# A change to a kernel

A Trainium2 kernel in raw Bass. Each change is traced through the code before it is run; then its result is given, and at the end why.

## The inputs

From the reference program:

~~~python
kernel_name = 'mk_prb_d2_jaxref_r8_b79b87'
~~~

The reference program's inputs, by name, type and shape:

~~~text
L0_attn_x: float32 [2, 2048, 256]
L0_attn_norm1_w: float32 [256]
L0_attn_wq: float32 [256, 128]
L0_attn_wk: float32 [256, 128]
L0_attn_wv: float32 [256, 256]
L0_attn_gk_w1: float32 [256, 16]
L0_attn_gk_w2: float32 [16, 128]
L0_attn_gk_b: float32 [128]
L0_attn_wg: float32 [256, 256]
L0_attn_gnorm_w: float32 [32]
L0_attn_wo: float32 [256, 256]
L0_attn_ffn_norm_w: float32 [256]
L0_attn_w_gate: float32 [256, 704]
L0_attn_w_up: float32 [256, 704]
L0_attn_w_down: float32 [704, 256]
L0_ffn_gate_w: float32 [14, 256]
L0_ffn_cls_w: float32 [14, 256]
L0_ffn_extra_scale: float32 [14]
L0_ffn_extra_bias: float32 [14]
L0_ffn_wg: float32 [14, 176, 256]
L0_ffn_wu: float32 [14, 176, 256]
L0_ffn_wd: float32 [14, 256, 176]
L0_ffn_sg: float32 [352, 256]
L0_ffn_su: float32 [352, 256]
L0_ffn_sd: float32 [256, 352]
L1_attn_norm_w: float32 [256]
L1_attn_in_proj_w: float32 [6448, 256]
L1_attn_conv_w: float32 [3072, 4]
L1_attn_conv_b: float32 [3072]
L1_attn_dt_bias: float32 [48]
L1_attn_A_log: float32 [48]
L1_attn_D_param: float32 [48]
L1_attn_inner_norm_w: float32 [3072]
L1_attn_out_proj_w: float32 [256, 3072]
L1_attn_conv_state: float32 [1, 3072, 3]
L1_attn_ssm_state: float32 [1, 48, 128, 64]
L1_ffn_router_w: float32 [256, 16]
L1_ffn_gate_w: float32 [16, 256, 96]
L1_ffn_up_w: float32 [16, 256, 96]
L1_ffn_down_w: float32 [16, 96, 256]
~~~

## The kernel

This version passes the check below. Parts that the changes do not touch are left out, as marked.

~~~python
from contextlib import ExitStack
import concourse.bass as bass
from concourse import mybir
F32 = mybir.dt.float32
F32R = mybir.dt.float32r
U32 = mybir.dt.uint32
I32 = mybir.dt.int32
ACT = mybir.ActivationFunctionType
ALU = mybir.AluOpType
AX = mybir.AxisListType
P = 128
B, T, D = 2, 2048, 256
# ... lines 13 to 15 left out
NJ = TS // P
# ... lines 17 to 23 left out
HM, PH, NST = 48, 64, 128
DI = HM * PH
NCT = DI // P
# ... lines 27 to 66 left out
def program(nc, xT, table, gla_w, gla_wo, wbc, moe0, ffn0, moe1, mamba, a_dram, outT):
    ctx = ExitStack()
    with ctx:
# ... lines 70 to 73 left out
        bank = ctx.enter_context(nc.psum_tensor("bank", [P, 8, TS], F32))
# ... lines 75 to 113 left out
        st = {n: sb(n, shape) for n, shape in (
# ... lines 115 to 118 left out
            ("w_tok", [P, B * T // P, HM]))}
# ... lines 120 to 127 left out
def places(dve, p, n0, E, NG, one, pick, comb, ranks, sums, tmp, past, numbers, count, found, base, out):
# ... lines 129 to 146 left out
    dve.tensor_tensor(below, upto, total, ALU.subtract).then_inc(p, 1)
    dve.tensor_scalar(parts.unsqueeze(2), eg(upto)[:, :, NG - 1:NG], 1.0 / P, (P - 0.5) / P, ALU.mult, ALU.add).then_inc(p, 1)
    made(8)
    dve.tensor_tensor(eg(sel), parts.unsqueeze(2).broadcast_to([P, E, NG]),
                      numbers[:, 1, 0:NG].unsqueeze(1).broadcast_to([P, E, NG]), ALU.is_ge).then_inc(p, 1)
    made(9)
    dve.tensor_reduce(blocks.unsqueeze(2), eg(sel), AX.X, ALU.add).then_inc(p, 1)
# ... lines 154 to 156 left out
    dve.tensor_tensor(first, upto_b, blocks, ALU.subtract).then_inc(p, 1)
    for i in range(2):
        dve.tensor_tensor(past[i], numbers[:, 1, i * HB:(i + 1) * HB].unsqueeze(2).broadcast_to([P, HB, E]),
                          upto_b.unsqueeze(1).broadcast_to([P, HB, E]), ALU.is_gt).then_inc(p, 1)
    made(14)
    dve.tensor_scalar(starts, first, float(P), base - 1.0, ALU.mult, ALU.add).then_inc(p, 1)
    for i in range(2):
        dve.tensor_reduce(numbers[:, 0, i * HB:(i + 1) * HB].unsqueeze(2), past[i], AX.X, ALU.add).then_inc(p, 1)
    dve.tensor_tensor(ge(pos), ge(ranks), eg(below).rearrange("p e g -> p g e"), ALU.add).then_inc(p, 1)
    dve.tensor_tensor(pick, pick, one, ALU.subtract).then_inc(p, 1)
    made(19)
    dve.tensor_scalar(out["expert"], numbers[:, 0], float(E - 1), 0.0, ALU.min, ALU.add).then_inc(p, 1)
    dve.tensor_tensor(ge(pos), ge(pos), starts.unsqueeze(1).broadcast_to([P, NG, E]), ALU.add).then_inc(p, 1)
# ... lines 170 to 175 left out
    dve.tensor_reduce(found[:, 0].unsqueeze(2), ge(sel), AX.X, ALU.add).then_inc(p, 1)
    dve.tensor_reduce(found[:, 1].unsqueeze(2), ge(total), AX.X, ALU.add).then_inc(p, 1)
    dve.tensor_reduce(out["weight"][:, 0].unsqueeze(2), ge(mask), AX.X, ALU.add).then_inc(p, 1)
    dve.tensor_reduce(out["weight"][:, 1].unsqueeze(2), ge(upto), AX.X, ALU.add).then_inc(p, 1)
# ... lines 180 to 183 left out
def layer0(nc, pool, bank, xT, gla_w, gla_wo, ffn0, m_dram, ffn_dram, wi_dram, wo_dram, acc_dram, moe0, moe1, down_drams, rows_dram,
# ... lines 185 to 191 left out
    with ExitStack() as own:
# ... lines 193 to 200 left out
        ph = Phase(nc, pool)
        with (nc.sbuf_tensor("gw_raw", [P, KD, 768], F32) as w_raw, nc.sbuf_tensor("gwo_raw", [P, KD, D], F32) as wo_raw,
# ... lines 203 to 211 left out
            def _(dve):
# ... lines 213 to 220 left out
                dve.tensor_tensor(w_lo[:], w_raw[:], w_hi[:].bitcast(F32), ALU.subtract)
                dve.tensor_tensor(wo_lo[:], wo_raw[:], wo_hi[:].bitcast(F32), ALU.subtract)
# ... lines 223 to 246 left out
        x_tok = xo[:].rearrange("p k t -> p (k t)").rearrange("p (j d) -> p j d", d=D)
# ... lines 248 to 254 left out
        ph = Phase(nc, pool)
# ... lines 256 to 258 left out
        def done(eng, name, g, per=1):
            if g >= 0:
                eng.wait_ge(ph[name], (g + 1) * per)
        def has(g):
            return 0 <= g < G
        def both(a):
            return a.unsqueeze(1).broadcast_to([P, KD, TS])
# ... lines 266 to 285 left out
        with nc.Block(no_gpsimd_drain=True) as block:
            @block.sync
            def _(sp):
                def fetch(n):
# ... lines 290 to 292 left out
                    elif n < NT:
                        parts = parts_of(n - NF)
                        R = len(parts)
# ... lines 296 to 321 left out
                def clear(a):
                    n = sorted_dram.shape[0] // G
                    rows = sorted_dram[a * n:(a + 1) * n].rearrange("(p r) d -> p r d", p=P)
                    sp.dma_start(rows, zeros[:].unsqueeze(1).broadcast_to([P, n // P, D])).then_inc(ph["cleared"], 16)
# ... lines 326 to 357 left out
                for k in BEATS:
# ... lines 359 to 361 left out
                    if has(a):
                        clear(a)
                        keep(split_of(k, 0))
                        done(sp, "x_tok", a)
                        sp.dma_start(rows_dram[a * TS:(a + 1) * TS].rearrange("(j p) d -> p j d", p=P), x_tok)\
# ... lines 367 to 400 left out
            def _(pe):
# ... lines 402 to 465 left out
                def token_rows(a):
# ... lines 467 to 473 left out
                    i.then_inc(ph["xt"], 1)
# ... lines 475 to 482 left out
                def values(a):
                    done(pe, "x_tok", a)
# ... lines 485 to 618 left out
            def _(act):
# ... lines 620 to 660 left out
                for k in BEATS:
# ... lines 662 to 681 left out
                    if has(a):
                        done(act, "xt", a)
                        done(act, "yms", a - 2)
                        act.activation(xo[:].rearrange("p k t -> p (k t)"),
                                       bank[:, 4:6, :].rearrange("p j d -> p (j d)"), ACT.Copy).then_inc(ph["x_tok"], 1)
# ... lines 687 to 765 left out
            def _(pl):
                def masked(c, n):
# ... lines 768 to 770 left out
                    pl.tensor_tensor(qb[:, n % 4], qe[:, n * CH:(n + 1) * CH].unsqueeze(1).broadcast_to([P, H0, CH]),
                                     col("headmask").unsqueeze(2).broadcast_to([P, H0, CH]), ALU.mult).then_inc(ph["qb"], 1)
# ... lines 773 to 782 left out
                def low(n):
# ... lines 784 to 786 left out
                    pl.tensor_tensor(s_out[:, MLP:2 * MLP], s_raw[:, 0:MLP], s_out[:, 0:MLP].bitcast(F32), ALU.subtract).then_inc(ph["low"], 1)
# ... lines 788 to 823 left out
            def _(dve):
# ... lines 825 to 834 left out
                def core(c, j):
# ... lines 836 to 839 left out
                    dve.tensor_tensor(am[:], bank[:, 6, :].rearrange("p (h c) -> p h c", h=H0),
                                      col("causal64").unsqueeze(1).broadcast_to([P, H0, CH]), ALU.mult).then_inc(ph["am"], 1)
# ... lines 842 to 848 left out
                def first_norm(a):
# ... lines 850 to 858 left out
                    done(dve, "xt", a - 3)
# ... lines 860 to 862 left out
                def first_low(a):
# ... lines 864 to 866 left out
                    dve.tensor_tensor(h_lo[:], h[:], h_hi[:].bitcast(F32), ALU.subtract).then_inc(ph["h_lo"], 1)
# ... lines 868 to 872 left out
                def second_low(f):
                    done(dve, "f_hi", f)
                    done(dve, "fu", (f - 1) * NT + NF - 1)
                    dve.tensor_tensor(f_lo[:], y[:], f_hi[:].bitcast(F32), ALU.subtract).then_inc(ph["f_lo"], 1)
                def wide(t):
                    return t.broadcast_to([P, NJ, E0])
                def route(a):
# ... lines 880 to 892 left out
                    dve.tensor_tensor(rt["sh"][:, :, 0:E0], rt["bi"][:, :, 0:E0], wide(rt["m"][:, :, 0:1]), ALU.subtract)\
                        .then_inc(ph["shifted"], 1)
                def choose(a):
# ... lines 896 to 903 left out
                    dve.tensor_tensor(rt["bi"][:, :, 0:E0], rt["pr"][:, :, 0:E0],
                                      col("bias0").unsqueeze(1).broadcast_to([P, NJ, E0]), ALU.add).then_inc(ph["biased"], 1)
                    dve.tensor_tensor(rt["sh"][:, :, 0:E0], rt["pr"][:, :, 0:E0],
                                      col("scale0").unsqueeze(1).broadcast_to([P, NJ, E0]), ALU.mult).then_inc(ph["scaled"], 1)
# ... lines 908 to 916 left out
                    io = col("iota")[:, 0:E0].unsqueeze(1).broadcast_to([P, NJ, E0])
# ... lines 918 to 949 left out
                def decay_sum(a):
                    done(dve, "l1", a)
                    done(dve, "minz", a)
                    dve.tensor_tensor(g_m[:], g_m[:], g_l[:], ALU.subtract).then_inc(ph["gs"], 1)
# ... lines 954 to 960 left out
                    dve.tensor_tensor(rest[:].rearrange("p (c t) -> p c t", c=NC0),
                                      c3[:, :, CH - 1:CH].broadcast_to([P, NC0, CH]), c3, ALU.subtract).then_inc(ph["rest"], 1)
# ... lines 963 to 971 left out
                def out_low(c):
                    done(dve, "og_hi", c)
                    done(dve, "gla_ps", c - 1)
                    dve.tensor_tensor(og_lo[:], xo[:], og_hi[:].bitcast(F32), ALU.subtract).then_inc(ph["og_lo"], 1)
# ... lines 976 to 993 left out
                def hidden_low(f, t):
# ... lines 995 to 997 left out
                    dve.tensor_tensor(u_lo[:, n % 2], su[:, n % 2], u_hi[:, n % 2].bitcast(F32), ALU.subtract).then_inc(ph["u_lo"], 1)
# ... lines 999 to 1004 left out
                def centre(a):
                    done(dve, "mean", a)
                    dve.tensor_tensor(xc[:], x[:], both(bank[:, 2, :]), ALU.subtract).then_inc(ph["xc"], 1)
# ... lines 1008 to 1013 left out
                for k in BEATS:
# ... lines 1015 to 1051 left out
                    for t in range(2, NT):
                        if has(f):
                            hidden(f, t)
                        if t == 4 and has(f):
                            done(dve, "s_hi", f)
                            dve.tensor_tensor(h_lo[:], xn[:, f % 3], h_hi[:].bitcast(F32), ALU.subtract).then_inc(ph["s_lo"], 1)
# ... lines 1058 to 1077 left out
def experts(nc, pool, bank, moe0, down_dram, sorted_dram, out_dram, disp, swdge, col):
# ... lines 1079 to 1081 left out
    with ExitStack() as own:
# ... lines 1083 to 1087 left out
        with ExitStack() as setup:
# ... lines 1089 to 1096 left out
            with nc.Block(no_gpsimd_drain=True) as block:
# ... lines 1098 to 1119 left out
                def _(dve):
                    for i in range(NI):
                        dve.wait_ge(ph["high"], 2 * (i + 1))
                        for k in range(KD):
                            dve.tensor_tensor(columns(gu_lo, i, k), tile_of(i, k), columns(gu_hi, i, k).bitcast(F32), ALU.subtract)\
                                .then_inc(ph["low"], 1)
                        if i in (4, 8):
                            h = i // 8
                            dve.wait_ge(ph["down_high"], h + 1)
                            dve.tensor_tensor(wd_lo[:, :, h, :], wd_raw[:, h], wd_hi[:, :, h, :].bitcast(F32), ALU.subtract)
            ph.clear()
        with ExitStack() as blocks:
# ... lines 1132 to 1137 left out
            XT, UG, HT, OUT = 0, 2, 4, 6
            ph = Phase(nc, pool)
            def done(eng, name, n):
                if n >= 0:
                    eng.wait_ge(ph[name], n + 1)
            def has(n):
                return 0 <= n < NB
# ... lines 1145 to 1147 left out
            with nc.Block(no_gpsimd_drain=True) as block:
                @block.sync
                def _(sp):
                    for k in range(-2 - RX, NB + 3):
                        n = k + 2 + RX
                        if has(n):
                            done(sp, "xt", n - RX)
# ... lines 1155 to 1166 left out
                def _(pe):
                    expert, EL = {}, 4
                    def turn(n):
                        pe.wait_ge(ph[f"x{n % RX}"], (n // RX + 1) * 16)
                        done(pe, "x_lo", n - 2)
                        for k in range(KD):
                            i = pe.transpose(bank[:, XT + n % 2, k * P:(k + 1) * P], x[:, n % RX, k * P:(k + 1) * P], col("ident"))
                        i.then_inc(ph["xt"], 1)
# ... lines 1175 to 1220 left out
                def _(act):
                    def high(n):
                        done(act, "xt", n)
                        done(act, "gu", n - 2)
                        act.activation(x_hi[:, n % 2].rearrange("p k t -> p (k t)"), bank[:, XT + n % 2, 0:D], ACT.Copy)\
# ... lines 1226 to 1250 left out
                def _(dve):
                    def low(n):
                        done(dve, "x_hi", n)
                        dve.tensor_tensor(x_lo[:, n % 2].rearrange("p k t -> p (k t)"), bank[:, XT + n % 2, 0:D],
                                          x_hi[:, n % 2].rearrange("p k t -> p (k t)").bitcast(F32), ALU.subtract).then_inc(ph["x_lo"], 1)
# ... lines 1256 to 1262 left out
                    def hidden_low(n):
                        done(dve, "h_hi", n)
                        dve.scalar_tensor_tensor(h_lo[:, n % 2].rearrange("p q t -> p (q t)"), bank[0:HH, HT + n % 2, 0:D], 0.5,
                                                 h_hi[:, n % 2].rearrange("p q t -> p (q t)").bitcast(F32), ALU.mult, ALU.subtract)\
# ... lines 1267 to 1275 left out
def front(nc, pool, bank, wbc, acc_dram, rows_out, sorted_dram, f_dram, a_drams, ea_drams, dec_dram, disp, disp1, swdge,
# ... lines 1277 to 1279 left out
    with ExitStack() as own:
# ... lines 1281 to 1285 left out
        ph = Phase(nc, pool)
        with nc.sbuf_tensor("fr_bc_raw", [P, KD, D], F32) as w_raw, nc.Block(no_gpsimd_drain=True) as block:
# ... lines 1288 to 1295 left out
            def _(dve):
# ... lines 1297 to 1303 left out
                dve.tensor_tensor(w_lo[:], w_raw[:], w_hi[:].bitcast(F32), ALU.subtract)
# ... lines 1305 to 1321 left out
        ph = Phase(nc, pool)
        def done(eng, name, g, per=1):
            if g >= 0:
                eng.wait_ge(ph[name], (g + 1) * per)
        def has(g):
            return 0 <= g < G
        def at(g):
            return g // NS, slice(g % NS * TS, (g % NS + 1) * TS)
        def both(t):
            return t.unsqueeze(1).broadcast_to([P, KD, TS])
        def groups(g):
            return slice(g * NJ, (g + 1) * NJ)
        def wide(t):
            return t.broadcast_to([P, NJ, NE])
# ... lines 1336 to 1339 left out
        with nc.Block(no_gpsimd_drain=True) as block:
            @block.sync
            def _(sp):
# ... lines 1343 to 1349 left out
                for i in range(4):
                    sp.dma_start(sorted_dram[i * n:(i + 1) * n].rearrange("(p r) d -> p r d", p=P),
                                 zeros[:].unsqueeze(1).broadcast_to([P, n // P, D])).then_inc(ph["cleared"], 16)
# ... lines 1353 to 1375 left out
            def _(pe):
                def rows_turned(a):
                    done(pe, "x_tok", a - 3)
# ... lines 1379 to 1419 left out
                def token_rows(c):
# ... lines 1421 to 1425 left out
                    i.then_inc(ph["xt"], 1)
# ... lines 1427 to 1478 left out
            def _(act):
                for k in BEATS:
# ... lines 1481 to 1513 left out
                    if has(c - 1):
                        done(act, "at_ps", c - 1)
                        for m, n in ((0, "a_tok"), (1, "w_tok")):
# ... lines 1517 to 1532 left out
                    if has(c):
                        done(act, "xt", c)
                        act.activation(x_all[:, groups(c), :].rearrange("p (q j) d -> p q (j d)", q=2), bank[:, 0:2, :], ACT.Copy)\
                            .then_inc(ph["x_tok"], 1)
# ... lines 1537 to 1546 left out
            def _(pl):
# ... lines 1548 to 1558 left out
                for k in BEATS:
# ... lines 1560 to 1566 left out
                    if k in SCATTER:
                        done(pl, "place", 0, PLACE_OPS)
                        done(pl, "cleared", 3, 16)
                        done(pl, "x_tok", NS - 1)
# ... lines 1571 to 1578 left out
            def _(dve):
                for k in BEATS:
# ... lines 1581 to 1587 left out
                    if has(c):
# ... lines 1589 to 1600 left out
                        dve.tensor_tensor(corr, ez, d, ALU.subtract).then_inc(ph["c"], 1)
                        done(dve, "rmax", c)
                        dve.tensor_tensor(rt["sh"][:], rt["lg"][:], wide(rt["m"][:, :, 0:1]), ALU.subtract).then_inc(ph["shifted"], 1)
# ... lines 1604 to 1607 left out
                    if has(b):
                        done(dve, "rstd", b)
                        done(dve, "base", b - 2)
                        done(dve, "xt", b - 2)
# ... lines 1612 to 1618 left out
                    if has(a):
# ... lines 1620 to 1622 left out
                        dve.tensor_tensor(xc[:], acc[:, a % RA], both(bank[:, 2, :]), ALU.subtract).then_inc(ph["xc"], 1)
                    if has(c):
# ... lines 1625 to 1653 left out
                        dve.tensor_tensor(rest.rearrange("p (j t) -> p j t", j=NJ),
                                          a3[:, :, P - 1:P].broadcast_to([HM, NJ, P]), a3, ALU.subtract).then_inc(ph["rest"], 1)
                    if has(b):
                        done(dve, "f_hi", b)
                        done(dve, "bc_ps", b - 1)
                        dve.tensor_tensor(f_lo[:], hm[:], f_hi[:].bitcast(F32), ALU.subtract).then_inc(ph["f_lo"], 1)
                    if has(c):
# ... lines 1661 to 1669 left out
                        io = col("iota")[:, 0:NE].unsqueeze(1).broadcast_to([P, NJ, NE])
# ... lines 1671 to 1680 left out
                        dve.tensor_tensor(st["cb"][:, js, :], bank[:, 4, :].rearrange("p (j t) -> p j t", j=NJ),
                                          col("causal128").unsqueeze(1).broadcast_to([P, NJ, P]), ALU.mult).then_inc(ph["cb"], 1)
# ... lines 1683 to 1695 left out
def experts1(nc, pool, bank, moe1, down_dram, sorted_dram, rows_out, acc_dram, disp1, swdge, x_all, col):
# ... lines 1697 to 1699 left out
    N = B * NB1
    NG = NS * NJ
    with ExitStack() as own:
# ... lines 1703 to 1707 left out
        with ExitStack() as setup:
# ... lines 1709 to 1721 left out
            with nc.Block(no_gpsimd_drain=True) as block:
# ... lines 1723 to 1744 left out
                def _(dve):
                    for i in range(NI):
                        if i in (0, RG // 2):
                            h = i // (RG // 2)
                            dve.wait_ge(ph["down_high"], h + 1)
                            dve.tensor_tensor(wd_lo[:, half(h)], wd_raw[:, half(h)], wd_hi[:, half(h)].bitcast(F32), ALU.subtract)\
                                .then_inc(ph["down_low"], 1)
                        dve.wait_ge(ph["high"], 2 * (i + 1))
                        for k in range(KD):
                            dve.tensor_tensor(columns(gu_lo, i, k), tile_of(i, k), columns(gu_hi, i, k).bitcast(F32), ALU.subtract)
# ... lines 1755 to 1764 left out
        IN, UG, HT, OUT, SUM = 0, 2, 4, 5, 6
        ph = Phase(nc, pool)
        def done(eng, name, n, per=1):
            if n >= 0:
                eng.wait_ge(ph[name], (n + 1) * per)
        def has(n):
            return 0 <= n < N
# ... lines 1772 to 1776 left out
        BEATS = range(-2, N + 3)
# ... lines 1778 to 1783 left out
        with nc.Block(no_gpsimd_drain=True) as block:
            @block.sync
            def _(sp):
# ... lines 1787 to 1798 left out
                for k in range(-2 - RX, N + 3):
                    n = k + 2 + RX
                    if has(n):
                        if n == NB1:
                            sent(sp, 1)
                        done(sp, "xt", n - RX)
# ... lines 1805 to 1820 left out
            def _(pe):
                expert, EL = {}, 4
                def turn(n):
# ... lines 1824 to 1827 left out
                    i.then_inc(ph["xt"], 1)
# ... lines 1829 to 1861 left out
                for k in BEATS:
# ... lines 1863 to 1866 left out
                    if has(k + 1) and (k + 1) % EL == 0:
                        n = min(EL, N - k - 1)
# ... lines 1869 to 1881 left out
            def _(act):
                def high(n):
                    done(act, "xt", n)
# ... lines 1885 to 1946 left out
            def _(dve):
                def low(n):
                    done(dve, "x_hi", n)
                    dve.tensor_tensor(x_lo[:, n % 2].rearrange("p k t -> p (k t)"), bank[:, IN + n % 2, 0:D],
                                      x_hi[:, n % 2].rearrange("p k t -> p (k t)").bitcast(F32), ALU.subtract).then_inc(ph["x_lo"], 1)
# ... lines 1952 to 1958 left out
                def hidden_low(n):
                    done(dve, "h_hi", n)
                    dve.scalar_tensor_tensor(h_lo[:, n % 2], bank[0:HH, HT, 0:P], 0.5, h_hi[:, n % 2].bitcast(F32),
                                             ALU.mult, ALU.subtract).then_inc(ph["h_lo"], 1)
# ... lines 1963 to 1995 left out
def ssm(nc, pool, bank, m_dram, wi_dram, wo_dram, a_drams, ea_drams, dec_dram, acc_dram, f_dram, outT, st, vec_dram, swdge, col):
    with ExitStack() as own:
        def sb(name, shape, dt=F32):
            return own.enter_context(nc.sbuf_tensor(name, shape, dt))
        b_tok, c_feat, cb, a_tok, w_tok = (st[n] for n in ("b_tok", "c_feat", "cb", "a_tok", "w_tok"))
        G = B * NS
        N, R, HALF = G * NCT, 3, NCT // 2
# ... lines 2003 to 2016 left out
        x_tok, xd = sb("x_tok", [P, NJ, P]), sb("xd", [P, NJ, P])
# ... lines 2018 to 2020 left out
        yz = sb("yz", [P, 2, TS])
        y_hi, y_lo = sb("y_hi", [P, TS], F32R), sb("y_lo", [P, TS], F32R)
# ... lines 2023 to 2025 left out
        X, Z, XT, INTRA, INTER, UPD, OUT = 1, 0, 2, 3, 4, 5, 6
        ph = Phase(nc, pool)
        def done(eng, name, g, per=1):
            if g >= 0:
                eng.wait_ge(ph[name], (g + 1) * per)
        def landed(eng, name, g, per=16):
            eng.wait_ge(ph[f"{name}{g % R}"], (g // R + 1) * per)
        def has(g):
            return 0 <= g < N
# ... lines 2035 to 2040 left out
        BEATS = range(N + 6)
        LAST = NCT - 1
        with nc.Block(no_gpsimd_drain=True) as block:
            @block.sync
            def _(sp):
# ... lines 2046 to 2053 left out
                def since_start(g):
                    done(sp, "t1", g - R)
                    t, s = g % NCT, g // NCT
                    for h in range(2):
                        src = ea_drams[s // NS][2 * t + h:2 * t + h + 1, step(s)].rearrange("o t -> (o t)")
                        sp.dma_start(ea[h * PH:(h + 1) * PH, g % R], src.partition_broadcast(PH)).then_inc(ph[f"ea{g % R}"], 16)
# ... lines 2060 to 2075 left out
                def start():
                    done(sp, "state", (NS - 1) * NCT - 1, NJ)
                    done(sp, "inter", (NS - 1) * NCT - 1)
                    sp.dma_start(chain[:, 0], m_dram[:, :, MP_ST:MP_W].rearrange("t p c -> p t c")).then_inc(ph["init"], 16)
                sp.wait_ge(swdge["vec"], 16)
                sp.dma_start(vec[:], vec_dram).then_inc(ph["vec"], 16)
                inputs(0)
                weights_in(0)
                log_decay(0)
                weights_in(1)
                log_decay(1)
                since_start(0)
                decays(0)
                sp.dma_start(chain[:, 0], m_dram[:, :, MP_ST:MP_W].rearrange("t p c -> p t c")).then_inc(ph["init"], 16)
                for k in range(0, N + 1):
                    if has(k + 2):
                        weights_in(k + 2)
                        log_decay(k + 2)
                    if has(k + 1):
                        since_start(k + 1)
                    if has(k - 1):
                        weights_out(k - 1)
                    s, t = k // NCT, k % NCT
                    if t == 4 and s + 1 < G:
                        inputs(s + 1)
                        decays(s + 1)
                    if t == 8 and 0 < s:
                        keep(s - 1)
                    if t == 8 and has(k):
                        sums(s)
                    if k == (NS - 1) * NCT + 4:
                        start()
                keep(G - 1)
                done(sp, "kept", G - 1, 16)
            @block.tensor
            def _(pe):
                def project(g, dst, m, name):
                    s = g // NCT
                    if g % NCT == 0:
                        pe.wait_ge(ph[f"f{s % 2}"], (s // 2 + 1) * 32)
                    for k in range(KD):
                        a = (2 * k + m) * P
                        i = mm3(pe, bank[:, dst, :], (wi[:, g % R, a:a + P], wi[:, g % R, MP_IN + a:MP_IN + a + P]),
                                (f[:, s % 2, 0, k, :], f[:, s % 2, 1, k, :]), k == 0, k == KD - 1)
                    i.then_inc(ph[name], 1)
                def scores(g):
                    done(pe, "x_tok", g)
                    done(pe, "t2", g - 1)
                    for j in range(NJ):
                        if j % 2 == 0:
                            done(pe, "mm", g * 2 + j // 2)
                        for h in range(2):
                            i = pe.matmul(bank[h * PH:(h + 1) * PH, INTRA, chunk(j)], x_tok[:, j, h * PH:(h + 1) * PH],
                                          mm[:, h, chunk(j)], start=True, stop=True)
                    i.then_inc(ph["intra"], 1)
                def update(g):
                    done(pe, "xd", g)
                    done(pe, "state", g - 1, NJ)
                    for j in range(NJ):
                        i = pe.matmul(bank[:, UPD, chunk(j)], b_tok[:, g // NCT * NJ + j, :], xd[:, j, :],
                                      start=True, stop=True)
                    i.then_inc(ph["u"], 1)
                def from_state(g):
                    done(pe, "state", g, NJ)
                    done(pe, "t1", g - 1)
                    for j in range(NJ):
                        a = g // NCT * TS + j * P
                        i = pe.matmul(bank[:, INTER, chunk(j)], before(g, j), c_feat[:, a:a + P], start=True, stop=True)
                    i.then_inc(ph["inter"], 1)
                def project_out(g):
                    t, s = g % NCT, g // NCT
                    done(pe, "y_lo", g)
                    landed(pe, "wo", g)
                    if t == 0:
                        done(pe, "evac", s - 1)
                    for m in range(KD):
                        a = m * P
                        i = mm3(pe, bank[:, OUT + m, :], (wo[:, g % R, a:a + P], wo[:, g % R, MP_OUT + a:MP_OUT + a + P]),
                                (y_hi[:], y_lo[:]), t == 0, t == LAST)
                    i.then_inc(ph["out"], 1)
# ... lines 2156 to 2166 stand in the diff
                    for j in range(NJ):
                        i = pe.transpose(bank[:, XT, chunk(j)], xs[:, g % 2, chunk(j)], col("ident"))
                    i.then_inc(ph["xt"], 1)
                for k in BEATS:
                    if has(k):
                        landed(pe, "wi", k)
                        done(pe, "tap", k - 1, NR)
                        project(k, X, 1, "xp")
                        done(pe, "zs", k - 1)
                        project(k, Z, 0, "zp")
                    if has(k - 1):
                        scores(k - 1)
                        update(k - 1)
                    if k - 2 in (0, NS * NCT):
                        pe.wait_ge(ph["init"], 16 * (k // (NS * NCT) + 1))
                    if has(k - 2):
                        from_state(k - 2)
                    e = k - 4
                    if has(e) and e % NCT == LAST:
                        mean_square(e // NCT)
                    if has(k - 4):
                        project_out(k - 4)
                    if has(k):
                        turn(k)
            @block.scalar
            def _(act):
                def convolve(g):
                    s, t = g // NCT, g % NCT
                    done(act, "xp", g)
                    act.wait_ge(ph["edge"], 2 * s + (t >= HALF) + 1)
                    if s < G - 1:
                        act.activation(halo[:, t, :], bank[:, X, TS - 3:TS], ACT.Copy).then_inc(ph["halo"], 1)
                    done(act, "xs", g - 1)
                    act.activation(cv[:, 3:TS], bank[:, X, 3:TS], ACT.Identity, bias=taps[:, t, 4:5], scale=taps[:, t, 3:4])\
                        .then_inc(ph["c0"], 1)
                def gate(g):
                    done(act, "zp", g)
                    done(act, "zs", g - 1)
                    act.activation(tz[:], bank[:, Z, :], ACT.Tanh, scale=0.5).then_inc(ph["tz"], 1)
                def differences(g, h):
                    s, t = g // NCT, g % NCT
                    if h == 0:
                        landed(act, "wide", g)
                        done(act, "mm", g - 1, 2)
                    for j in range(NJ):
                        i = act.activation(mt[:, h, chunk(j)], a_wide[:, g % R, h, chunk(j)], ACT.Relu,
                                           bias=a_tok[:, s * NJ + j, 2 * t + h:2 * t + h + 1], scale=-1.0)
                    if h:
                        i.then_inc(ph["arg"], 1)
# ... lines 2216 to 2221 stand in the diff
                    done(act, "y2", g - 1)
                    act.activation(ys[:], y[:], ACT.Square).then_inc(ph["ys"], 1)
                def decays(g):
                    done(act, "arg", g)
                    for q in range(2):
                        ts = slice(q * TS // 2, (q + 1) * TS // 2)
                        act.activation(mt[:, :, ts], mt[:, :, ts], ACT.Exp, scale=-1.0).then_inc(ph["ex"], 1)
                def output_high(g):
                    done(act, "yz", g)
                    done(act, "out", g - 1)
                    act.activation(y_hi[:], yz[:, g % 2], ACT.Copy).then_inc(ph["y_hi"], 1)
# ... lines 2233 to 2239 stand in the diff
                    done(act, "evac", s - 1)
                    act.activation(yr[:], bank[:, XT, :], ACT.Ln, bias=col("eps5")).then_inc(ph["yr_ln"], 1)
                    done(act, "yr_ln", s)
                    act.activation(yr[:], yr[:], ACT.Exp, scale=-0.5).then_inc(ph["yr"], 1)
                act.wait_ge(ph["vec"], 16)
                act.activation(taps[:], vec[:, :, 0:5], ACT.Copy, scale=0.5).then_inc(ph["taps"], 1)
                act.wait_ge(ph["taps"], 1)
                for k in BEATS:
                    if has(k):
                        convolve(k)
                    if has(k - 4):
                        output_high(k - 4)
                    if has(k):
                        gate(k)
                        differences(k, 0)
                        tanh(k)
                    if has(k - 3):
                        square(k - 3)
                    if has(k):
                        differences(k, 1)
                    e = k - 4
                    if has(e) and e % NCT == LAST:
                        inverse_norm(e // NCT)
                    if has(k):
                        decays(k)
                        tokens(k)
            @block.gpsimd
            def _(pl):
                def decayed(g):
                    s = g // NCT
                    done(pl, "intra", g - 1)
                    for q in range(2):
                        done(pl, "ex", g * 2 + q)
# ... lines 2273 to 2286 stand in the diff
                    done(pl, "ys", g - 1)
                    done(pl, "yz", g - 1)
                    pl.tensor_tensor(y[:], t1[:], t2[:, g % 2], ALU.add).then_inc(ph["y"], 1)
                    done(pl, "y", g)
                    done(pl, "zs", g)
                    done(pl, "y_lo", g - 2)
                    pl.tensor_tensor(yz[:, g % 2], y[:], zs[:, g % NS], ALU.mult).then_inc(ph["yz"], 1)
                def squares(g):
                    s, t = g // NCT, g % NCT
                    done(pl, "ys", g)
                    done(pl, "y2", g - 1)
                    if t == 0:
                        done(pl, "yms", s - 1)
                        pl.tensor_copy(y2[:], ys[:]).then_inc(ph["y2"], 1)
                    else:
                        pl.tensor_tensor(y2[:], y2[:], ys[:], ALU.add).then_inc(ph["y2"], 1)
                def edge(s, half, i):
                    ts = slice(half * HALF, (half + 1) * HALF)
                    n = 6 * (2 * s + half)
                    src = halo[:, ts, :] if s % NS else vec[:, ts, 8:11]
                    def tap(k, width):
                        return taps[:, ts, k:k + 1].broadcast_to([P, HALF, width])
                    if i == 0 and s % NS:
                        done(pl, "halo", (s - 1) * NCT + half * HALF + HALF - 1)
                    if i < 3:
                        o = (first, first1, first2)[i]
                        pl.tensor_tensor(o[:, ts, :], src[:, :, i:3], tap(i, 3 - i), ALU.mult).then_inc(ph["edge_op"], 1)
                    else:
                        pl.wait_ge(ph["edge_op"], n + i)
                    if i == 3:
                        pl.tensor_tensor(first[:, ts, 0:2], first[:, ts, 0:2], first1[:, ts, :], ALU.add).then_inc(ph["edge_op"], 1)
                    if i == 4:
                        pl.tensor_tensor(first[:, ts, 0:1], first[:, ts, 0:1], first2[:, ts, :], ALU.add).then_inc(ph["edge_op"], 1)
                    if i == 5:
                        pl.tensor_tensor(first[:, ts, :], first[:, ts, :], tap(4, 3), ALU.add).then_inc(ph["edge_op"], 1)
                        pl.wait_ge(ph["edge_op"], n + 6)
                        pl.sem_inc(ph["edge"], 1)
                pl.wait_ge(ph["taps"], 1)
                for i in range(12):
                    edge(0, i // 6, i % 6)
# ... lines 2327 to 2333 stand in the diff
                    s, t = k // NCT, k % NCT
                    if 0 <= t - HALF - 1 < 6 and s + 1 < G:
                        edge(s + 1, 0, t - HALF - 1)
                    if 0 <= t - 1 < 6 and 0 < s < G:
                        edge(s, 1, t - 1)
            @block.vector
            def _(dve):
                def convolve(g):
                    s, t = g // NCT, g % NCT
                    done(dve, "c0", g)
                    dve.wait_ge(ph["edge"], 2 * s + (t >= HALF) + 1)
                    dve.scalar_tensor_tensor(cv[:, 0:3], bank[:, X, 0:3], taps[:, t, 3:4], first[:, t, :],
                                             ALU.mult, ALU.add).then_inc(ph["tap"], 1)
                    for k in range(NR - 1):
                        if k:
                            dve.wait_ge(ph["tap"], g * NR + k + 1)
                        a = NR - 1 - k
                        dve.scalar_tensor_tensor(cv[:, a:TS], bank[:, X, 0:TS - a], taps[:, t, k:k + 1], cv[:, a:TS],
                                                 ALU.mult, ALU.add).then_inc(ph["tap"], 1)
                def gate(g):
                    done(dve, "tz", g)
                    done(dve, "yz", g - NS)
                    dve.scalar_tensor_tensor(zs[:, g % NS], tz[:], 1.0, bank[:, Z, :], ALU.add, ALU.mult).then_inc(ph["zs"], 1)
                def silu(g):
                    done(dve, "th", g)
                    done(dve, "t2", g - 2)
                    dve.scalar_tensor_tensor(xs[:, g % 2], bank[:, XT, :], 1.0, cv[:], ALU.add, ALU.mult).then_inc(ph["xs"], 1)
                def scan(g):
                    s, t = g // NCT, g % NCT
                    done(dve, "u", g)
                    if t == 0:
                        dve.wait_ge(ph[f"dec{s % 2}"], (s // 2 + 1) * 16)
                    done(dve, "inter", g - 2)
                    if g >= NCT:
                        done(dve, "state", g - NCT, NJ)
                    if g in (0, NS * NCT):
                        dve.wait_ge(ph["init"], 16 * (g // (NS * NCT) + 1))
                    for j in range(NJ):
                        if j:
                            dve.wait_ge(ph["state"], g * NJ + j)
                        after = part[:, g % 2, j, :] if j < NJ - 1 else chain[:, (s + 1) % 2, t, :]
                        if j == NJ - 1 and s % NS == NS - 1:
                            dve.sem_inc(ph["state"], 1)
                            break
                        for h in range(2):
                            hs = slice(h * PH, (h + 1) * PH)
                            d = (2 * t + h) * NJ + j
                            i = dve.scalar_tensor_tensor(after[:, hs], before(g, j)[:, hs], dec[:, s % 2, d:d + 1],
                                                         bank[:, UPD, j * P + h * PH:j * P + (h + 1) * PH], ALU.mult, ALU.add)
                        i.then_inc(ph["state"], 1)
                def own_tokens(g):
                    done(dve, "intra", g)
                    done(dve, "y", g - 2)
                    dve.scalar_tensor_tensor(t2[:, g % 2], xs[:, g % 2], vec[:, g % NCT, 5:6], bank[:, INTRA, :],
                                             ALU.mult, ALU.add).then_inc(ph["t2"], 1)
                def state_part(g):
                    done(dve, "inter", g)
# ... lines 2391 to 2400 stand in the diff
                    o = bank[:, OUT:OUT + KD, :]
                    dve.tensor_tensor(o, o, yr[:].unsqueeze(1).broadcast_to([P, KD, TS]), ALU.mult).then_inc(ph["scaled"], 1)
                    done(dve, "scaled", s)
                    done(dve, "acc", s, 16)
                    dve.tensor_tensor(acc[:], o, acc[:], ALU.add).then_inc(ph["evac"], 1)
                dve.wait_ge(ph["taps"], 1)
                for k in BEATS:
# ... lines 2408 to 2418 stand in the diff
                        scan(k - 1)
                        own_tokens(k - 1)
                    if has(k - 2):
                        state_part(k - 2)
        ph.clear()
def kernel(**inputs):
    import numpy as np
    import concourse.bacc as bacc
    from concourse.bass_utils import run_bass_kernel_spmd as run
    w = {n: np.asarray(a) for n, a in inputs.items()}
    def feat(a):
        return a.reshape(KD, P, -1).transpose(1, 0, 2)
    x = w["L0_attn_x"]
    arrays = {"xT": x.transpose(0, 2, 1).reshape(B, KD, P, T).transpose(0, 2, 1, 3)}
    tab = np.zeros((P, TABLE_W), np.float32)
    def put(name, a):
        a = np.asarray(a, np.float32)
        a0, _ = _cols[name]
        a = a.reshape(a.shape[0], -1)
        tab[0:a.shape[0], a0:a0 + a.shape[1]] = a
    p, f = np.arange(P)[:, None], np.arange(TS)[None, :]
    put("ident", np.eye(P))
    put("mean", np.full((P, P), 1.0 / D))
    put("mean32", (p // HV == f[:, :P] // HV) / float(HV))
    put("mean_di", np.full((P, P), 1.0 / DI))
    put("scan64", np.broadcast_to(f % CH != 0, (P, TS)))
    put("scan128", np.broadcast_to(f % P != 0, (P, TS)))
    put("causal64", p % CH <= f[:, :CH])
    put("causal128", p <= f[:, :P])
    put("headmask", p // HK == f[:, :H0])
    put("bdmask", p // HK == f[:, :D] // HV)
    put("iota", np.broadcast_to(f[:, :NE], (P, NE)))
    put("bias0", np.broadcast_to(w["L0_ffn_extra_bias"], (P, E0)))
    put("scale0", np.broadcast_to(w["L0_ffn_extra_scale"], (P, E0)))
    put("norm1", feat(w["L0_attn_norm1_w"]))
    put("ffn_norm", feat(w["L0_attn_ffn_norm_w"]))
    put("norm_m", feat(w["L1_attn_norm_w"]))
    put("eps6", np.full((P, 1), 1e-6))
    put("eps5", np.full((P, 1), 1e-5))
    put("gk_b", w["L0_attn_gk_b"][:, None])
    put("gnorm", np.tile(w["L0_attn_gnorm_w"], P // HV)[:, None])
    put("dt_bias", w["L1_attn_dt_bias"][:, None])
    put("A_log", w["L1_attn_A_log"][:, None])
    put("router0", feat(np.concatenate([w["L0_ffn_cls_w"].T, w["L0_ffn_gate_w"].T], 1)))
    put("router1", feat(w["L1_ffn_router_w"]))
    put("gk1", feat(w["L0_attn_gk_w1"]))
    put("gk2", w["L0_attn_gk_w2"])
    win = w["L1_attn_in_proj_w"]
    put("wdt", feat(win[2 * DI + 2 * NST:].T))
    arrays["table"] = tab
    arrays["gla_w"] = feat(np.concatenate([w["L0_attn_wq"], w["L0_attn_wk"], w["L0_attn_wg"], w["L0_attn_wv"]], 1))
    arrays["gla_wo"] = feat(w["L0_attn_wo"])
    arrays["wbc"] = feat(win[2 * DI:2 * DI + 2 * NST].T)
    def hidden_tiles(gate, up, down):
        n = gate.shape[0] // P
        gu = np.stack([gate, up]).reshape(2, n, P, KD, P).transpose(1, 4, 3, 0, 2).reshape(n, P, -1)
        return np.concatenate([gu, down.reshape(n, P, D)], 2)
    def by_expert(a):
        return a.reshape(NE, -1, 8, D).transpose(1, 0, 2, 3).reshape(-1, D)
    def padded(a):
        n = -a.shape[0] % (2 * P)
        return np.concatenate([a, np.zeros((n, D), a.dtype)])
    arrays["ffn0"] = hidden_tiles(padded(w["L0_attn_w_gate"].T), padded(w["L0_attn_w_up"].T), padded(w["L0_attn_w_down"]))
    parts = []
    for routed, shared, down in (("wg", "sg", False), ("wu", "su", False), ("wd", "sd", True)):
        r, s = w["L0_ffn_" + routed], w["L0_ffn_" + shared]
        if down:
            r, s = r.transpose(0, 2, 1), s.T
        parts.append(by_expert(np.concatenate([r, s.reshape(NE - E0, -1, D)])))
    arrays["moe0"] = hidden_tiles(*parts)
    arrays["moe1"] = hidden_tiles(by_expert(w["L1_ffn_gate_w"].transpose(0, 2, 1)),
                                  by_expert(w["L1_ffn_up_w"].transpose(0, 2, 1)), by_expert(w["L1_ffn_down_w"]))
    zx = win[:2 * DI].reshape(2, NCT, P, KD, P).transpose(1, 4, 3, 0, 2).reshape(NCT, P, -1)
    vec = np.zeros((NCT, P, 8), np.float32)
    vec[:, :, 0:4] = w["L1_attn_conv_w"].reshape(NCT, P, NR)
    vec[:, :, 4] = w["L1_attn_conv_b"].reshape(NCT, P)
    vec[:, :, 5] = np.repeat(w["L1_attn_D_param"], PH).reshape(NCT, P)
    vec[:, :, 6] = w["L1_attn_inner_norm_w"].reshape(NCT, P)
    cs = np.zeros((NCT, P, 4), np.float32)
    cs[:, :, 0:3] = w["L1_attn_conv_state"].reshape(NCT, P, NR - 1)
    init = w["L1_attn_ssm_state"].reshape(NCT, 2, NST, PH).transpose(0, 2, 1, 3).reshape(NCT, P, P)
    arrays["mamba"] = np.concatenate([zx, w["L1_attn_out_proj_w"].T.reshape(NCT, P, D), vec, cs, init], 2)
    nc = bacc.Bacc("TRN2", target_bir_lowering=False, num_devices=1)
    arrays = {n: np.ascontiguousarray(a) for n, a in arrays.items()}
    aps = {n: nc.dram_tensor(n + "_dram", a.shape, F32, kind="ExternalInput").ap() for n, a in arrays.items()}
    a_dram = nc.dram_tensor("a_scratch", (HM, T), F32, kind="Internal").ap()
    out = nc.dram_tensor("out_dram", (B, P, KD, T), F32, kind="ExternalOutput").ap()
# ... lines 2506 to 2509 left out
~~~

## The check

Each version is built for the chip and then run in the instruction-level simulator with its race detector on. The run must end, and the outputs must be finite and agree with the reference within bounds. A version can fail by a data race, a semaphore race, a deadlock, NaN or inf, wrong values, a read of memory that it has not written, or a refusal by the build. The simulator fills memory that was never written with NaN and refuses most reads of bytes that still belong to an earlier tile.

## Change 1, to the kernel above

~~~diff
--- before.py
+++ after.py
@@ -2156,11 +2156,13 @@
                 def mean_square(s):
                     done(pe, "y2", s * NCT + LAST)
                     done(pe, "x_tok", min(s * NCT + LAST + 3, N - 1))
+                    done(pe, "xd", min(s * NCT + LAST + 3, N - 1))
                     done(pe, "xs", min(s * NCT + LAST + 4, N - 1))
                     pe.matmul(bank[:, XT, :], col("mean_di"), y2[:], start=True, stop=True).then_inc(ph["yms"], 1)
                 def turn(g):
                     done(pe, "xs", g)
                     done(pe, "x_tok", g - 1)
+                    done(pe, "xd", g - 1)
                     s, t = g // NCT, g % NCT
                     if t >= 3:
                         done(pe, "yr_ln", s - 1)
@@ -2216,6 +2218,7 @@
                 def tanh(g):
                     done(act, "tap", g, NR)
                     done(act, "x_tok", g - 1)
+                    done(act, "xd", g - 1)
                     act.activation(bank[:, XT, :], cv[:], ACT.Tanh).then_inc(ph["th"], 1)
                 def square(g):
                     done(act, "y", g)
@@ -2233,7 +2236,6 @@
                 def tokens(g):
                     done(act, "xt", g)
                     done(act, "intra", g - 1)
-                    done(act, "xd", g - 1)
                     act.activation(x_tok[:].rearrange("p j c -> p (j c)"), bank[:, XT, :], ACT.Copy).then_inc(ph["x_tok"], 1)
                 def inverse_norm(s):
                     done(act, "yms", s)
@@ -2273,14 +2275,10 @@
                         js, ts = slice(s * NJ + q * 2, s * NJ + q * 2 + 2), slice(q * TS // 2, (q + 1) * TS // 2)
                         pl.tensor_tensor(mm[:, :, ts], mt[:, :, ts], cb[:, js, :].rearrange("p j t -> p (j t)")
                                          .unsqueeze(1).broadcast_to([P, 2, TS // 2]), ALU.mult).then_inc(ph["mm"], 1)
-                def to_end(g):
-                    s, t = g // NCT, g % NCT
-                    done(pl, "x_tok", g)
-                    done(pl, "u", g - 1)
-                    pl.tensor_tensor(xd[:].rearrange("p j (h c) -> p j h c", h=2),
-                                     x_tok[:].rearrange("p j (h c) -> p j h c", h=2),
-                                     w_tok[:, s * NJ:(s + 1) * NJ, 2 * t:2 * t + 2].unsqueeze(3)
-                                     .broadcast_to([P, NJ, 2, PH]), ALU.mult).then_inc(ph["xd"], 1)
+                def output_low(g):
+                    done(pl, "y_hi", g)
+                    done(pl, "out", g - 1)
+                    pl.tensor_tensor(y_lo[:], yz[:, g % 2], y_hi[:].bitcast(F32), ALU.subtract).then_inc(ph["y_lo"], 1)
                 def outputs(g):
                     done(pl, "t2", g)
                     done(pl, "t1", g)
@@ -2327,7 +2325,8 @@
                 for k in BEATS:
                     if has(k - 1):
                         decayed(k - 1)
-                        to_end(k - 1)
+                    if has(k - 4):
+                        output_low(k - 4)
                     if has(k - 3):
                         outputs(k - 3)
                         squares(k - 3)
@@ -2391,10 +2390,14 @@
                     landed(dve, "ea", g, 32)
                     done(dve, "y", g - 1)
                     dve.tensor_tensor(t1[:], bank[:, INTER, :], ea[:, g % R], ALU.mult).then_inc(ph["t1"], 1)
-                def output_low(g):
-                    done(dve, "y_hi", g)
-                    done(dve, "out", g - 1)
-                    dve.tensor_tensor(y_lo[:], yz[:, g % 2], y_hi[:].bitcast(F32), ALU.subtract).then_inc(ph["y_lo"], 1)
+                def to_end(g):
+                    s, t = g // NCT, g % NCT
+                    done(dve, "x_tok", g)
+                    done(dve, "u", g - 1)
+                    dve.tensor_tensor(xd[:].rearrange("p j (h c) -> p j h c", h=2),
+                                      bank[:, XT, :].rearrange("p (j h c) -> p j h c", j=NJ, h=2),
+                                      w_tok[:, s * NJ:(s + 1) * NJ, 2 * t:2 * t + 2].unsqueeze(3)
+                                      .broadcast_to([P, NJ, 2, PH]), ALU.mult).then_inc(ph["xd"], 1)
                 def evacuate(s):
                     done(dve, "out", s * NCT + LAST)
                     done(dve, "yr", s)
@@ -2408,11 +2411,10 @@
                     e = k - 5
                     if has(e) and e % NCT == LAST:
                         evacuate(e // NCT)
+                    if has(k - 1):
+                        to_end(k - 1)
                     if has(k):
                         convolve(k)
-                    if has(k - 4):
-                        output_low(k - 4)
-                    if has(k):
                         gate(k)
                         silu(k)
                     if has(k - 1):
~~~

### Trace

1. The hunks, in order.
- `mean_square`: adds a PE wait on `xd` index `min(s*NCT+LAST+3, N-1)` before writing bank XT=2.
- `turn`: adds a PE wait on `xd` g-1 before the transposes into XT.
- `tanh`: adds an ACT wait on `xd` g-1 before writing XT.
- `tokens`: drops the ACT wait on `xd` g-1 before writing `x_tok`.
- Pool: `to_end` leaves; `output_low` arrives (reads `yz`, `y_hi`; writes `y_lo`; increments `y_lo`).
- Pool loop: `to_end(k-1)` is replaced by `output_low(k-4)`, ahead of `outputs(k-3)`.
- DVE: `output_low` leaves; `to_end` arrives, reading `bank[:, XT, :]` instead of `x_tok`, writing `xd`.
- DVE loop: `to_end(k-1)` runs before `convolve(k)`, and `output_low(k-4)` is gone.

2. Does bank XT hold the value that `to_end` needs? PE writes it with `pe.transpose(bank[:, XT, chunk(j)], ...)`, j=0..3, 128 columns each, incrementing `xt`. `tokens(g)` waits for `xt` g and copies the bank unscaled into `x_tok`. `to_end(g)` waits for `x_tok` g, so the transposes and the ACT read are both complete. View `(j h c)` with j=4, h=2 gives c=64, the old column order. Layout and values agree.

3. Who may overwrite XT before that read ends? The writers are `tanh(g+1)`, `turn(g+1)` and `mean_square`.
- `tanh(g+1)` now waits `done(act, "xd", g)`, and `xd` is incremented by the completed DVE read.
- `turn(g+1)` waits for `xs` g+1, which follows that tanh, and for `xd` g directly.
- `mean_square(s)` runs in beat k=s*24+27 and waits for `xd` k-1 and `xs` k. For s=0, k=27, it requires `xd` 26, `x_tok` 26 and `xs` 27, covering every earlier XT access.
- For the last chunk, k=N+3; the wait clips to `xd` N-1, produced by `to_end(N-1)` in DVE beat N.

4. Can ACT and DVE, or PE and DVE, meet in XT? The Trainium skill's "PSUM — Partial Sum Buffer" page says that even two reads by different engines on one bank and quadrant collide. The read by `tokens(g)` ends before `x_tok` g, hence before `to_end(g)`. The next ACT access is `tanh(g+1)`, behind `xd` g. `inverse_norm` reads XT after `yms`; at k=27 `to_end(26)` is past and `to_end(27)` needs `tokens(27)`, later on the same ACT queue. `turn(27)` has t=3 and waits for `yr_ln` 0, so PE does not overwrite the mean while it is read. Every pair is ordered.

5. Is `x_tok` safe without the `xd` wait in `tokens`? Its only remaining reader in the printed code is `scores(g-1)` on PE, and `done(act, "intra", g - 1)` orders that read before the new write. DVE no longer touches `x_tok`, so the removed wait had no reader left to guard.

6. `xd`: `update(g-1)` reads it and increments `u`; `to_end(g)` waits for `u` g-1 before writing. `update(g)` waits for `xd` g. DVE is the sole incrementer, once per g. For g=0 the `u` wait is skipped and the buffer has no earlier reader.

7. `y_lo`: on Pool, `output_low(g)` waits for `y_hi` g, which follows `yz` g, so its inputs are complete. `out` g-1 orders PE's old read before the write. Could ACT rewrite `y_hi` while Pool still reads it? `output_high(g+1)` waits for `out` g, and `project_out(g)` waited for `y_lo` g, so Pool had finished. `yz[:, g % 2]` is rewritten at g+2 behind `y_lo` g, and that implies the `y_hi` read also ended.

8. Do the waits removed with the moved blocks cover anything else? Pool loses `x_tok` g and `u` g-1. `decayed` keeps `intra` g-1 for `mm` and `ex` for `mt`. `edge(s+1, 0, 0)` runs at t=13, after `decayed` waited for `ex` of t=12; ACT passed `tap` of that tile first, so DVE has finished `first` tiles 0..11. For half 1 at t=1, `ex` of t=0 gives the same bound on tiles 12..23 of the previous chunk. DVE loses `y_hi` and `out`: `gate` retains `yz` g-4, `t2` retains `y` g-2, `t1` retains `y` g-1, and `xs` retains `t2` g-2 plus the chain through `th`, `x_tok` and `xt`. Nothing printed is exposed.

9. Does the new order deadlock? First trips: beat 0 runs convolve, tanh, silu, turn and tokens with no `to_end`. In beat 1, DVE waits for `x_tok` 0, already due from ACT beat 0, then increments `xd` 0; ACT `tanh(1)` and PE `update(0)` proceed.
Middle, k=30: `to_end(29)` needs `tokens(29)`, hence `turn(29)`, `intra` 28 and PE beat 29. PE beat 29 needs `y_lo` 25, from Pool beat 29, which needs `y_hi` 25, from ACT beat 29 after `convolve(29)`. That needs `xp` 29, `xs` 28 and the edge. None depends on DVE beat 30.

10. Could Pool blocking on `y_hi` k-4 before `outputs(k-3)` close a cycle? ACT reaches `output_high(k-4)` after `convolve(k)`, needing `xp` k, `xs` k-1 and an edge count. `xp` k needs PE beat k-1. Edges for half 0 finish at t=18 of the previous chunk, for half 1 at t=6, needed at t=12. `yz` k-4 is from Pool beat k-1 and `out` k-5 from PE beat k-1. DVE `own_tokens(k-1)` needs `y` k-3 from Pool beat k, which does not need it in return: `outputs(k-3)` uses `t2` and `t1` k-3 from beats k-2 and k-1. No cycle.

11. Chunk boundary: with e=23, DVE beat 28 starts with `evacuate(0)`, needing `out` 23 and `yr` 0. PE beat 27 supplies `out` 23 from Pool beat 27's `y_lo` 23; ACT beat 27 supplies `yr`. Pool `squares(24)`, beat 27, waits for `yms` 0 after it has issued `mm` and `y_lo`, which PE needs first. PE then needs `xs` 27, and DVE can reach `silu(27)` since `yz` 23 came in Pool beat 26. Last trips: `output_low(N-1)` runs in Pool beat N+3, and `evacuate` in beat N+4. Both drain. The left-out SP lines cannot be checked for their waits.

12. Operand legality: `to_end` on DVE has one PSUM and one SBUF input and an SBUF output; free extents are 4, 2, 64, with `w_tok` steps 48, 1, 0, three free dimensions. Pool's `output_low` uses only SBUF, and rounding into `y_lo` (F32R) follows the same subtract form. No allocation grows.

13. Forecast: no fault is found on any schedule. The riskiest new access is the DVE read of XT in `to_end`; `done(act, "xd", g - 1)` in `tanh` and the matching PE waits close it, with `done(dve, "x_tok", g)` on the other side. The remaining doubt is a wait in left-out lines.

Verdict before the run: it passes the check (chance of passing: 93 in 100).

### Result

The version passed the check. It also gave the right result on a Trainium2 chip.

## Why change 1 passed

A near version failed with a data race:

~~~text
PsumBankConflict: PSUM bank conflict (core 0): Activation READ(bank) and the earlier DVE READ(bank) both use PSUM bank 2, partitions 0-31, and nothing orders them: the earlier instruction is DVE instruction #2046 and engine Activation is only synchronized with DVE instructions through #2045.
Prior Instruction I-47676 : DVE TensorTensor wait:S[sig29]>=1 out=[dt.float32@xd_set:[[512, 128], [1, 512]]] in=[dt.float32@bank_set+1024:[[4096, 128], [1, 512]], dt.float32@w_tok_set:[[1536, 128], [48, 4], [1, 2], [0, 64]]] op=AluOpType.mult  update:S[sig35]++1
[cut]
~~~

From that version to this one:

~~~diff
--- before.py
+++ after.py
@@ -2393,5 +2393,5 @@
                 def to_end(g):
                     s, t = g // NCT, g % NCT
-                    done(dve, "xt", g)
+                    done(dve, "x_tok", g)
                     done(dve, "u", g - 1)
                     dve.tensor_tensor(xd[:].rearrange("p j (h c) -> p j h c", h=2),
@@ -2412,4 +2412,6 @@
                     if has(e) and e % NCT == LAST:
                         evacuate(e // NCT)
+                    if has(k - 1):
+                        to_end(k - 1)
                     if has(k):
                         convolve(k)
@@ -2421,6 +2423,4 @@
                     if has(k - 2):
                         state_part(k - 2)
-                    if has(k):
-                        to_end(k)
         ph.clear()
 def kernel(**inputs):
~~~

The easiest place to break it is the new DVE read of `bank[:, XT, :]` in `to_end`. ACT also reads that bank, in `tokens(g)`. `done(dve, "x_tok", g)` keeps the two apart, because `x_tok` is incremented by the completed ACT copy out of the bank. On the far side, `done(act, "xd", g - 1)` in `tanh` and the `xd` waits in `turn` and `mean_square` hold back the next accesses.

The near version waited with `done(dve, "xt", g)`. `xt` says only that PE's transposes have finished, and `tokens(g)` starts from the same signal, so both reads could be in flight together. The message names an Activation READ and the earlier DVE READ of bank 2, with nothing ordering them. Its DVE input `bank_set+1024` is 2 × 512, which is XT, and `w_tok` with steps 48, 1, 0 identifies `to_end`. The wait value of 1 makes g = 0 likely, and `tokens(0)` the likely ACT reader.

The deciding rule, that two engines may not read one bank and quadrant unordered, is in the message and in the Trainium skill's PSUM page. That page reports wrong data and an error for such reads on trn2. The near version on a chip: not run. The later call position is not needed for this order, since the `x_tok` wait alone gives it.

The trace in hindsight. The forecast was right. Step 4 decided it: the ACT read ends before `x_tok` g, hence before `to_end(g)`, and read against read was treated as a collision. Step 3 closed the overwrites.

Step 11 is false in part: "after it has issued `mm` and `y_lo`, which PE needs first". In PE beat 27, `mean_square(0)` precedes `project_out(23)`, so `mm` 26 is needed before `yms` 0, but `y_lo` 23 only after it. The absence of a cycle stands. Step 5 is false in its words "DVE no longer touches `x_tok`": before the change it was Pool's `to_end` that read `x_tok`, and no printed DVE line of `ssm` did. Its conclusion stands, because the removed `xd` wait guarded that Pool read and the read is gone.

The recounted values hold: NCT 24, N 192, `mean_square` at beat 24s+27, edges ending at t=18 and t=6, and evacuation at beat 28. The pass settles the doubt about waits in the left-out SP lines for the checker, and the chip run gave a right result. No step rested on a guess.

To carry over. When a second engine is given a direct read of a PSUM bank that another engine also reads, check that a wait, directly or through a chain of waits, puts one of the two reads after the completion of the other, not merely both after the write both readers wait for. Then check that every later writer of the bank waits for the new reader.
